# Per-engine counters for the transposed-weight copies, and the GPSIMD wait/issue pattern in the weight split and softmax normalisation

A Trainium2 kernel in raw Bass, reviewed for correctness before it was run.

## The reference

~~~python
import numpy as np
import jax
import jax.numpy as jnp
def _softmax(x, axis=-1):
    return jax.nn.softmax(x, axis=axis)
def _gelu(x):
    return jax.nn.gelu(x, approximate=True)
def _silu(x):
    return jax.nn.silu(x)
def _sigmoid(x):
    return jax.nn.sigmoid(x)
def _layernorm(x, axis=-1, eps=1e-05):
    m = jnp.mean(x, axis=axis, keepdims=True)
    v = jnp.var(x, axis=axis, keepdims=True)
    return (x - m) / jnp.sqrt(v + eps)
def _scatter_add(tgt, idx, src, axis=0):
    return tgt.at[idx].add(src)
def _segment_sum(src, seg, n):
    return jax.ops.segment_sum(src, seg, n)
kernel_name = 'mk_xattn_ffn_d1_seqx_r8_9e84fe'
def setup_inputs(seed: int=0):
    np.random.seed(seed)
    _w = jnp.asarray
    def _rec_inputs():
        import jax
        import jax.numpy as jnp
        _rk = jax.random.key(seed)
        x = -0.0003929 + 0.9999 * jax.random.normal(jax.random.fold_in(_rk, 1), (4, 256, 256), jnp.float32)
        _lenS = 256 - jax.random.randint(jax.random.fold_in(_rk, 7), (4,), 0, max(1, 256 // 4) + 1, jnp.int32)
        _lenS2 = 256 - jax.random.randint(jax.random.fold_in(_rk, 8), (4,), 0, max(1, 256 // 4) + 1, jnp.int32)
        _ctx_1024P = jax.random.normal(jax.random.fold_in(_rk, 11), (4, 16, 128), jnp.float32)
        _ctx_1024c = jax.random.dirichlet(jax.random.fold_in(_rk, 511), 0.3 * jnp.ones((16,), jnp.float32), (4, 256))
        _ctx_1024t = jnp.einsum('bsk,bkd->bsd', _ctx_1024c, _ctx_1024P)
        _ctx_1024t = _ctx_1024t * jax.lax.rsqrt(jnp.mean(jnp.square(_ctx_1024t)) + 1e-12) * 0.953939
        ctx_1024 = 0.000227908 + 0.99994 * (_ctx_1024t + 0.3 * jax.random.normal(jax.random.fold_in(_rk, 611), (4, 256, 128), jnp.float32))
        return (x, ctx_1024)
    x, ctx_1024 = _rec_inputs()
    def _L0_xattn_setup():
        import jax, jax.numpy as jnp
        import numpy as np
        EPS = 1e-05
        def rmsnorm(x, g, eps=EPS):
            var = jnp.mean(jnp.square(x), axis=-1, keepdims=True)
            return x * jax.lax.rsqrt(var + eps) * g
        key = jax.random.key(seed)
        ks = jax.random.split(key, 8)
        B, Sq, Skv = (2, 512, 64)
        dim, cdim, H, D = (256, 128, 16, 128)
        inner = H * D
        s = lambda f: 1.0 / np.sqrt(f)
        return {'hidden_states': jax.random.normal(ks[0], (B, Sq, dim), jnp.float32), 'encoder_hidden_states': jax.random.normal(ks[1], (B, Skv, cdim), jnp.float32), 'Wq': jax.random.normal(ks[2], (dim, inner), jnp.float32) * s(dim), 'Wk': jax.random.normal(ks[3], (cdim, inner), jnp.float32) * s(cdim), 'Wv': jax.random.normal(ks[4], (cdim, inner), jnp.float32) * s(cdim), 'Wo': jax.random.normal(ks[5], (inner, dim), jnp.float32) * s(inner), 'gq': jnp.ones((D,), jnp.float32), 'gk': jnp.ones((D,), jnp.float32)}
    _L0_xattn_all = _L0_xattn_setup()
    _L0_xattn_in = {k: v for k, v in _L0_xattn_all.items() if k in ('Wq', 'Wk', 'Wv', 'Wo', 'gq', 'gk')}
    del _L0_xattn_all
    def _L0_ffn_setup():
        import jax, jax.numpy as jnp
        import numpy as np
        DIM = 256
        HIDDEN = 1024
        GROUP = 64
        def _ternary_weight(w, group_size):
            wb = w.astype(jnp.bfloat16)
            wg = wb.reshape(-1, group_size)
            scale = jnp.clip(jnp.mean(jnp.abs(wg), axis=-1, keepdims=True), 1e-08, None)
            q = jnp.clip(jnp.round(wg / scale), -1.0, 1.0)
            qs = (q * scale).reshape(w.shape).astype(w.dtype)
            return w + jax.lax.stop_gradient(qs - w)
        def _rms_norm(x):
            eps = jnp.asarray(jnp.finfo(x.dtype).eps, x.dtype)
            ms = jnp.mean(jnp.square(x), axis=-1, keepdims=True)
            return x * jax.lax.rsqrt(ms + eps)
        key = jax.random.key(seed)
        k_x, k_fc, k_proj = jax.random.split(key, 3)
        x = jax.random.normal(k_x, (4, 512, DIM), dtype=jnp.float32)
        W_fc = jax.random.normal(k_fc, (HIDDEN, DIM), dtype=jnp.float32) / np.sqrt(DIM)
        W_proj = jax.random.normal(k_proj, (DIM, HIDDEN), dtype=jnp.float32) / np.sqrt(HIDDEN)
        return {'x': x, 'W_fc': W_fc, 'W_proj': W_proj}
    _L0_ffn_all = _L0_ffn_setup()
    _L0_ffn_in = {k: v for k, v in _L0_ffn_all.items() if k in ('W_fc', 'W_proj')}
    del _L0_ffn_all
    return {'x': x, 'ctx_1024': ctx_1024, 'L0_xattn_Wq': _L0_xattn_in['Wq'], 'L0_xattn_Wk': _L0_xattn_in['Wk'], 'L0_xattn_Wv': _L0_xattn_in['Wv'], 'L0_xattn_Wo': _L0_xattn_in['Wo'], 'L0_xattn_gq': _L0_xattn_in['gq'], 'L0_xattn_gk': _L0_xattn_in['gk'], 'L0_ffn_W_fc': _L0_ffn_in['W_fc'], 'L0_ffn_W_proj': _L0_ffn_in['W_proj']}
def reference(x, ctx_1024, L0_xattn_Wq, L0_xattn_Wk, L0_xattn_Wv, L0_xattn_Wo, L0_xattn_gq, L0_xattn_gk, L0_ffn_W_fc, L0_ffn_W_proj):
    import jax
    import jax.numpy as jnp
    def _L0_xattn_ref(hidden_states, encoder_hidden_states, Wq, Wk, Wv, Wo, gq, gk):
        import jax, jax.numpy as jnp
        import numpy as np
        EPS = 1e-05
        def rmsnorm(x, g, eps=EPS):
            var = jnp.mean(jnp.square(x), axis=-1, keepdims=True)
            return x * jax.lax.rsqrt(var + eps) * g
        B, Sq, _ = hidden_states.shape
        Skv = encoder_hidden_states.shape[1]
        D = gq.shape[0]
        H = Wq.shape[1] // D
        scale = 1.0 / np.sqrt(D)
        q = (hidden_states @ Wq).reshape(B, Sq, H, D)
        k = (encoder_hidden_states @ Wk).reshape(B, Skv, H, D)
        v = (encoder_hidden_states @ Wv).reshape(B, Skv, H, D)
        q = rmsnorm(q, gq)
        k = rmsnorm(k, gk)
        scores = jnp.einsum('bqhd,bkhd->bhqk', q, k) * scale
        attn = jax.nn.softmax(scores, axis=-1)
        out = jnp.einsum('bhqk,bkhd->bqhd', attn, v)
        out = out.reshape(B, Sq, H * D)
        return out @ Wo
    def _L0_ffn_ref(x, W_fc, W_proj):
        import jax, jax.numpy as jnp
        import numpy as np
        DIM = 256
        HIDDEN = 1024
        GROUP = 64
        def _ternary_weight(w, group_size):
            wb = w.astype(jnp.bfloat16)
            wg = wb.reshape(-1, group_size)
            scale = jnp.clip(jnp.mean(jnp.abs(wg), axis=-1, keepdims=True), 1e-08, None)
            q = jnp.clip(jnp.round(wg / scale), -1.0, 1.0)
            qs = (q * scale).reshape(w.shape).astype(w.dtype)
            return w + jax.lax.stop_gradient(qs - w)
        def _rms_norm(x):
            eps = jnp.asarray(jnp.finfo(x.dtype).eps, x.dtype)
            ms = jnp.mean(jnp.square(x), axis=-1, keepdims=True)
            return x * jax.lax.rsqrt(ms + eps)
        w1 = _ternary_weight(W_fc, GROUP)
        h = jnp.einsum('bsd,hd->bsh', x, w1)
        h = jnp.square(jax.nn.relu(h))
        hn = _rms_norm(h)
        w2 = _ternary_weight(W_proj, GROUP)
        return jnp.einsum('bsh,dh->bsd', hn, w2)
    x = x + _L0_xattn_ref(_layernorm(x, axis=-1), ctx_1024, L0_xattn_Wq, L0_xattn_Wk, L0_xattn_Wv, L0_xattn_Wo, L0_xattn_gq, L0_xattn_gk)
    x = x + _L0_ffn_ref(_layernorm(x, axis=-1), L0_ffn_W_fc, L0_ffn_W_proj)
    return x
_drawn_inputs = setup_inputs
def setup_inputs(seed=0):
    import zlib
    import numpy as np
    out = dict(_drawn_inputs(seed))
    spreads = {'L0_xattn_gq': (1.0, 0.2), 'L0_xattn_gk': (1.0, 0.2)}
    factors = {}
    for name, (base, spread) in spreads.items():
        noise = np.random.default_rng([zlib.crc32(name.encode()), seed]).standard_normal(out[name].shape)
        drawn = base * np.exp(spread * noise) if base else spread * noise
        out[name] = jnp.asarray(drawn.astype(out[name].dtype))
    for name, factor in factors.items():
        out[name] = (out[name] * factor).astype(out[name].dtype)
    return out
~~~

## The kernel before

This version failed with a semaphore race:

~~~text
SemaphoreRace: DVE (I-2041) waits for semaphore $132 s_wtc >= 2, which can be met by Activation (I-393) (incremented it to 2) and also by Activation (I-393) (incremented it to 2), Activation (I-396) (incremented it to 4): on hardware the wait may pass after either.
~~~

~~~python
import concourse.bass as bass
from concourse import mybir
from contextlib import ExitStack
def xattn_ffn(nc, x, ctx, Wq, Wk, Wv, Wo, gq, gk, W_fc, W_proj, out):
    f32 = mybir.dt.float32
    f32r = mybir.dt.float32r
    bf16 = mybir.dt.bfloat16
    ALU = mybir.AluOpType
    ACT = mybir.ActivationFunctionType
    AX = mybir.AxisListType
    P = 128
    B, SQ, DIM = x.shape
    SKV, CD = ctx.shape[1:]
    D = gq.shape[0]
    H = Wq.shape[1] // D
    HID = W_fc.shape[0]
    GROUP = 64
    TOK = B * SQ
    NT = TOK // P
    KC = DIM // P
    HT = HID // P
    HALF = TOK // 2
    QT = SQ // P
    KT = SKV // P
    T4 = HALF // P
    STEPS = 2 * H
    NG = KC * HID // GROUP
    EPS = 1e-5
    EPS_F = 2.0 ** -23
    CLIP = 1.00117176771164e-08
    x_v = x.rearrange("b (t p) d -> p (b t) d", p=P)
    ctx_v = ctx.rearrange("b (t p) d -> p (b t) d", p=P)
    out_v = out.rearrange("b (t p) d -> p (b t) d", p=P)
    es = ExitStack()
    with es:
        def sb(name, shape, dt=f32):
            return es.enter_context(nc.sbuf_tensor(name, shape, dt))
        def sem(name):
            return es.enter_context(nc.semaphore(name))
        xt = sb("xt", [P, NT, DIM])
        ct = sb("ct", [P, NT, CD])
        Wr = sb("Wr", [P, H, KC + 1, D])
        Wvr = sb("Wvr", [P, H, D])
        Wor = sb("Wor", [P, H, DIM])
        gqt = sb("gqt", [P, 1])
        gkt = sb("gkt", [P, 1])
        gg = sb("gg", [P, 1])
        fcr = sb("fcr", [P, HT * DIM])
        pjr = sb("pjr", [P, KC * HID])
        ident = sb("ident", [P, P])
        identb = sb("identb", [P, P], bf16)
        ones = sb("ones", [P, 1])
        mhalf = sb("mhalf", [P, NT])
        stats = sb("stats", [P, NT, 6])
        mv = sb("mv", [P, NT, 2])
        lnv = sb("lnv", [P, NT])
        rstd = sb("rstd", [P, NT])
        xn = sb("xn", [P, NT, DIM])
        xTh = sb("xTh", [P, KC, TOK], f32r)
        xTl = sb("xTl", [P, KC, TOK], f32r)
        cTh = sb("cTh", [P, TOK], f32r)
        cTl = sb("cTl", [P, TOK], f32r)
        ch = sb("ch", [P, NT, CD], f32r)
        cl = sb("cl", [P, NT, CD], f32r)
        WvT = xn[:, :, :].rearrange("p t d -> p (t d)").rearrange("p (h c) -> p h c", h=H)
        WWh = sb("WWh", [P, H, DIM], f32r)
        WWl = sb("WWl", [P, H, DIM], f32r)
        wbits = Wvr[:, :, :].rearrange("p h d -> p (h d)").bitcast(bf16)
        wb = wbits[:, 0:NG * GROUP].rearrange("p (n k) -> p n k", k=GROUP)
        neg = wbits[:, NG * GROUP:2 * NG * GROUP].rearrange("p (n k) -> p n k", k=GROUP)
        w1b = sb("w1b", [P, HT, DIM], bf16)
        w2b = sb("w2b", [P, KC, HID], bf16)
        gsum = sb("gsum", [P, NG])
        gsc = sb("gsc", [P, NG], bf16)
        gth = sb("gth", [P, 2, NG])
        w1T = sb("w1T", [P, KC, HID], f32r)
        w2T = sb("w2T", [P, HT, DIM], f32r)
        Wsh = sb("Wsh", [P, KC + 1, D], f32r)
        Wsl = sb("Wsl", [P, KC + 1, D], f32r)
        ksq = sb("ksq", [P, T4, D])
        ssk = sb("ssk", [P, T4])
        kv = sb("kv", [P, T4])
        rk = sb("rk", [P, T4])
        kn = sb("kn", [P, T4, D])
        kh = sb("kh", [P, HALF], f32r)
        kl = sb("kl", [P, HALF], f32r)
        qsq = sb("qsq", [P, HALF])
        qh = sb("qh", [P, HALF], f32r)
        ql = sb("ql", [P, HALF], f32r)
        qv = sb("qv", [P, T4])
        fq = sb("fq", [P, T4])
        mx = [sb(f"mx{b}", [P, QT]) for b in range(2)]
        nb = [sb(f"nb{b}", [P, QT]) for b in range(2)]
        su = [sb(f"su{b}", [P, QT]) for b in range(2)]
        rs = [sb(f"rs{b}", [P, QT]) for b in range(2)]
        Pr = [sb(f"Pr{b}", [P, QT, SKV]) for b in range(2)]
        PTh = sb("PTh", [P, KT, SQ], f32r)
        PTl = sb("PTl", [P, KT, SQ], f32r)
        Oh = [sb(f"Oh{b}", [P, SQ], f32r) for b in range(2)]
        Ol = [sb(f"Ol{b}", [P, SQ], f32r) for b in range(2)]
        flat3 = "p a b -> p (a b)"
        hr = [Pr[0][:, :, :].rearrange(flat3), Pr[1][:, :, :].rearrange(flat3)]
        hs = [kn[:, :, :].rearrange(flat3), ksq[:, :, :].rearrange(flat3)]
        h4 = [qsq, sb("h41", [P, HALF])]
        fv = sb("fv", [P, NT])
        fr = sb("fr", [P, NT])
        yo = xn
        def bank(name):
            return es.enter_context(nc.psum_tensor(name, [P, 512], f32))
        bA = bank("bA")
        bB = bank("bB")
        bS = [bank("bS0"), bank("bS1")]
        bPT = bank("bPT")
        bO = bank("bO")
        bY = [bank("bY0"), bank("bY1")]
        turn_banks = [bS[0], bS[1], bPT, bO, bY[0], bY[1]]
        s_x = sem("s_x"); s_c = sem("s_c"); s_g = sem("s_g"); s_w = [sem(f"s_w{n}") for n in range(2)]
        s_wv = sem("s_wv"); s_wo = sem("s_wo"); s_fc = sem("s_fc"); s_pj = sem("s_pj")
        s_out = sem("s_out")
        s_const0 = sem("s_const0"); s_const = sem("s_const")
        s_mh = sem("s_mh"); s_gg = sem("s_gg")
        s_st = sem("s_st"); s_mv = sem("s_mv"); s_lnv = sem("s_lnv"); s_rstd = sem("s_rstd"); s_xn = sem("s_xn")
        s_turn = sem("s_turn")
        s_th = sem("s_th"); s_tl = sem("s_tl")
        s_ch = sem("s_ch"); s_cl = sem("s_cl")
        s_wvT = sem("s_wvT"); s_wvc = sem("s_wvc")
        s_ww = sem("s_ww"); s_wwh = sem("s_wwh"); s_wwl = sem("s_wwl")
        s_tern = sem("s_tern"); s_wb = sem("s_wb")
        s_wt = sem("s_wt"); s_wtc = sem("s_wtc")
        k_done = sem("k_done"); q_done = sem("q_done"); kt_done = sem("kt_done"); ssq_done = sem("ssq_done")
        s_done = [sem("s_done0"), sem("s_done1")]
        pt_done = sem("pt_done"); av_done = sem("av_done"); y_done = sem("y_done")
        ksq_done = sem("ksq_done"); qsq_done = sem("qsq_done"); qh_done = sem("qh_done")
        pth_done = sem("pth_done"); kh_done = sem("kh_done"); oh_done = sem("oh_done")
        exp_done = [sem("exp_done0"), sem("exp_done1")]
        red_done = sem("red_done"); kv_done = sem("kv_done"); kn_done = sem("kn_done"); ql_done = sem("ql_done")
        ptl_done = sem("ptl_done"); kl_done = sem("kl_done"); ol_done = sem("ol_done"); qv_done = sem("qv_done")
        mx_done = [sem("mx_done0"), sem("mx_done1")]
        nb_done = [sem("nb_done0"), sem("nb_done1")]
        rec_done = [sem("rec_done0"), sem("rec_done1")]
        rk_done = sem("rk_done"); fq_done = sem("fq_done"); ws_hi = sem("ws_hi"); ws_done = sem("ws_done")
        pn_done = [sem("pn_done0"), sem("pn_done1")]
        x1_done = sem("x1_done")
        f1_done = sem("f1_done"); hr_done = sem("hr_done"); hs_done = sem("hs_done")
        sh_done = sem("sh_done"); sl_done = sem("sl_done"); h4_done = sem("h4_done")
        f2_done = sem("f2_done"); fv_done = sem("fv_done"); fr_done = sem("fr_done"); yo_done = sem("yo_done")
        WWsteps = H // 2
        TURNS_LN = KC * TOK // 512
        TURNS_C = TOK // 512
        sTh = WWh[:, :, :].rearrange("p h d -> p (h d)").rearrange("p (j t) -> p j t", j=HT)
        sTl = WWl[:, :, :].rearrange("p h d -> p (h d)").rearrange("p (j t) -> p j t", j=HT)
        h_banks = [bA, bB, bS[0]]
        f_banks = [[bY[0], bY[1]], [bS[1], bPT]]
        block = es.enter_context(nc.Block())
        @block.sync
        def _(sp):
            HH = 4
            sp.dma_start(ct[:, :, :], ctx_v).then_inc(s_c, 16)
            sp.dma_start(xt[:, :, :], x_v).then_inc(s_x, 16)
            for n, (a, b) in enumerate(((0, HH), (HH, H))):
                sp.dma_start(Wr[:, a:b, KC, :], Wk[:, a * D:b * D].rearrange("p (h d) -> p h d", d=D)).then_inc(s_w[n], 16)
                for c in range(KC):
                    sp.dma_start(Wr[:, a:b, c, :],
                                 Wq[c * P:(c + 1) * P, a * D:b * D].rearrange("p (h d) -> p h d", d=D)).then_inc(s_w[n], 16)
                if n == 0:
                    sp.dma_start(Wvr[:, :, :], Wv.rearrange("p (h d) -> p h d", d=D)).then_inc(s_wv, 16)
                    sp.dma_start(Wor[:, :, :], Wo.rearrange("(h p) n -> p h n", p=P)).then_inc(s_wo, 16)
            sp.dma_start(fcr[:, :].rearrange("p (j d) -> p j d", j=HT),
                         W_fc.rearrange("(j p) d -> p j d", p=P)).then_inc(s_fc, 16)
            sp.dma_start(pjr[:, :].rearrange("p (t h) -> p t h", t=KC),
                         W_proj.rearrange("(t p) h -> p t h", p=P)).then_inc(s_pj, 16)
            for n in range(4):
                sp.wait_ge(yo_done, n + 1)
                sp.dma_start(out_v[:, 2 * n:2 * n + 2, :], yo[:, 2 * n:2 * n + 2, :]).then_inc(s_out, 16)
            sp.wait_ge(s_out, 64)
        @block.gpsimd
        def _(gp):
            gp.memset(mhalf[:, :], -0.5).then_inc(s_mh, 1)
            gp.memset(ones[:, :], 1.0).then_inc(s_const, 1)
            gp.memset(ident[:, :], 0.0).then_inc(s_const0, 1)
            gp.memset(identb[:, :], 0.0).then_inc(s_const0, 1)
            gp.wait_ge(s_const0, 2)
            for m in (ident, identb):
                gp.affine_select(out=m[:, :], in_=m[:, :], compare_op=ALU.not_equal, fill=1.0,
                                 base=0, pattern=[[-1, P]], channel_multiplier=1).then_inc(s_const, 1)
            gp.wait_ge(s_mh, 1)
            def split_w(n, h):
                if not isinstance(n, int) or n >= 1:
                    gp.wait_ge(q_done, n)
                gp.tensor_copy(Wsh[:, :, :], Wr[:, h, :, :]).then_inc(ws_hi, 1)
                gp.wait_ge(ws_hi, n + 1)
                gp.wait_ge(s_mh, 1)
                gp.tensor_tensor(Wsl[:, :, :], Wr[:, h, :, :], Wsh[:, :, :].bitcast(f32),
                                 ALU.subtract).then_inc(ws_done, 1)
            def norm(n, b):
                gp.wait_ge(rec_done[b], n + 1)
                gp.wait_ge(s_mh, 1)
                for t in range(QT):
                    last = gp.tensor_scalar(Pr[b][:, t, :], Pr[b][:, t, :], rs[b][:, t:t + 1], 1.0,
                                            ALU.mult, ALU.mult)
                last.then_inc(pn_done[b], 1)
            def rsqrt_k(n):
                gp.wait_ge(kv_done, n + 1)
                gp.tensor_tensor(rk[:, :], kv[:, :], mhalf[:, 0:T4], ALU.pow).then_inc(rk_done, 1)
            def rsqrt_q(n):
                gp.wait_ge(qv_done, n + 1)
                gp.tensor_tensor(fq[:, :], qv[:, :], mhalf[:, 0:T4], ALU.pow).then_inc(fq_done, 1)
            gp.wait_ge(s_w[0], 48)
            split_w(0, 0)
            gp.wait_ge(s_lnv, 1)
            gp.tensor_tensor(rstd[:, :], lnv[:, :], mhalf[:, :], ALU.pow).then_inc(s_rstd, 1)
            rsqrt_k(0)
            split_w(1, 1)
            rsqrt_q(0)
            norm(0, 0)
            gp.wait_ge(s_w[1], 48)
            def body(i, h2, ahead=True, split=True):
                if ahead:
                    rsqrt_k(i + 1)
                norm(i, 1)
                if split:
                    split_w(i + 2, h2)
                if ahead:
                    rsqrt_q(i + 1)
                    norm(i + 1, 0)
            with gp.Fori(0, H - 2) as i:
                body(i, i + 2)
            body(H - 2, 0)
            body(H - 1, 1)
            with gp.Fori(H, STEPS - 2) as i:
                body(i, i + 2 - H)
            body(STEPS - 2, 0, split=False)
            body(STEPS - 1, 0, ahead=False, split=False)
            for g in range(2):
                gp.wait_ge(s_lnv, 2 + g)
                gp.tensor_tensor(rstd[:, g * T4:(g + 1) * T4], lnv[:, g * T4:(g + 1) * T4], mhalf[:, 0:T4],
                                 ALU.pow).then_inc(s_rstd, 1)
            for g in range(2):
                for j in range(HT):
                    m = g * HT + j
                    gp.wait_ge(hs_done, m + 1)
                    if m >= 2:
                        gp.wait_ge(f2_done, m - 1)
                    gp.tensor_tensor(h4[m % 2][:, :], hs[m % 2][:, :], hs[m % 2][:, :], ALU.mult).then_inc(h4_done, 1)
                gp.wait_ge(fv_done, g + 1)
                gp.tensor_tensor(fr[:, g * T4:(g + 1) * T4], fv[:, g * T4:(g + 1) * T4], mhalf[:, 0:T4],
                                 ALU.pow).then_inc(fr_done, 1)
        @block.scalar
        def _(act):
            act.dma_start(gqt[:, :], gq.rearrange("(p o) -> p o", o=1)).then_inc(s_g, 16)
            act.dma_start(gkt[:, :], gk.rearrange("(p o) -> p o", o=1)).then_inc(s_g, 16)
            act.wait_ge(s_c, 16)
            act.activation(ch[:, :, :], ct[:, :, :], ACT.Copy).then_inc(s_ch, 1)
            for n in range(TURNS_C + TURNS_LN):
                act.wait_ge(s_turn, n + 1)
                if n < TURNS_C:
                    dst = cTh[:, n * 512:(n + 1) * 512]
                else:
                    c, g = divmod(n - TURNS_C, 2)
                    dst = xTh[:, c, g * 512:(g + 1) * 512]
                act.activation(dst, turn_banks[n][:, :], ACT.Copy).then_inc(s_th, 1)
            def sq_k(n):
                act.wait_ge(k_done, n + 1)
                if not isinstance(n, int) or n >= 1:
                    act.wait_ge(kv_done, n)
                act.activation(ksq[:, :, :].rearrange("p t d -> p (t d)"), bB[:, :], ACT.Square).then_inc(ksq_done, 1)
            def q_parts(n):
                act.wait_ge(q_done, n + 1)
                act.activation(qsq[:, :], bA[:, :], ACT.Square).then_inc(qsq_done, 1)
                act.activation(qh[:, :], bA[:, :], ACT.Copy).then_inc(qh_done, 1)
            def pt_hi(i, b):
                act.wait_ge(pt_done, 2 * i + b + 1)
                act.activation(PTh[:, :, :].rearrange("p k q -> p (k q)"), bPT[:, :], ACT.Copy).then_inc(pth_done, 1)
            def k_hi(n):
                act.wait_ge(kt_done, n + 1)
                act.activation(kh[:, :], bB[:, :], ACT.Copy, scale=gg[:, 0:1]).then_inc(kh_done, 1)
            def o_hi(i, b):
                act.wait_ge(av_done, 2 * i + b + 1)
                act.activation(Oh[b][:, :], bO[:, b * SQ:(b + 1) * SQ], ACT.Copy).then_inc(oh_done, 1)
            def exps(n, b):
                act.wait_ge(nb_done[b], n + 1)
                for t in range(QT):
                    last = act.activation(Pr[b][:, t, :], bS[b][:, t * SKV:(t + 1) * SKV], ACT.Exp,
                                          bias=nb[b][:, t:t + 1], scale=fq[:, QT * b + t:QT * b + t + 1],
                                          accum_out=su[b][:, t:t + 1])
                last.then_inc(exp_done[b], 1)
            sq_k(0)
            q_parts(0)
            for n in range(H // 4):
                act.wait_ge(s_wvT, n + 1)
                act.activation(WvT[:, 4 * n:4 * n + 4, :].rearrange("p h c -> p (h c)"),
                               turn_banks[n][:, :], ACT.Copy).then_inc(s_wvc, 1)
            for n in range(WWsteps):
                act.wait_ge(s_ww, n + 1)
                act.activation(WWh[:, 2 * n:2 * n + 2, :].rearrange("p h d -> p (h d)"),
                               turn_banks[2 + n % 4][:, :], ACT.Copy).then_inc(s_wwh, 1)
            act.wait_ge(s_gg, 1)
            k_hi(0)
            exps(0, 0)
            exps(0, 1)
            def body(i, ahead=True):
                if ahead:
                    sq_k(i + 1)
                    q_parts(i + 1)
                pt_hi(i, 0)
                if ahead:
                    k_hi(i + 1)
                o_hi(i, 0)
                pt_hi(i, 1)
                if ahead:
                    exps(i + 1, 0)
                o_hi(i, 1)
                if ahead:
                    exps(i + 1, 1)
            with act.Fori(0, STEPS - 1) as i:
                body(i)
            body(STEPS - 1, ahead=False)
            for n in range(8):
                act.wait_ge(s_wt, n + 1)
                if n % 2 == 0:
                    if n < 4:
                        dst = w1T[:, n // 2, (n % 2) * 512:(n % 2 + 1) * 512]
                    else:
                        dst = w2T[:, 2 * (n - 4):2 * (n - 4) + 2, :].rearrange("p j d -> p (j d)")
                    act.activation(dst, turn_banks[n % 4][:, :].bitcast(bf16)[:, 0:512], ACT.Copy).then_inc(s_wtc, 1)
            for n in range(TURNS_LN):
                act.wait_ge(s_turn, TURNS_C + TURNS_LN + n + 1)
                g, c = divmod(n, 2)
                act.activation(xTh[:, c, g * 512:(g + 1) * 512], turn_banks[n][:, :], ACT.Copy).then_inc(s_th, 1)
            for m in range(2 * HT):
                act.wait_ge(f1_done, m + 1)
                act.activation(hr[m % 2][:, :], h_banks[m % 3][:, :], ACT.Relu).then_inc(hr_done, 1)
                act.wait_ge(hr_done, m + 1)
                if m >= 2:
                    act.wait_ge(sl_done, m - 1)
                    act.wait_ge(h4_done, m - 1)
                act.activation(hs[m % 2][:, :], hr[m % 2][:, :], ACT.Square).then_inc(hs_done, 1)
        @block.tensor
        def _(pe):
            def three(dst, sth, stl, mvh, mvl, start, stop, **kw):
                pe.matmul(dst, sth, mvh, start=start, stop=False, **kw)
                pe.matmul(dst, sth, mvl, start=False, stop=False, **kw)
                return pe.matmul(dst, stl, mvh, start=False, stop=stop, **kw)
            pe.wait_ge(s_const, 3)
            pe.wait_ge(s_c, 16)
            for n in range(TURNS_C):
                for t in range(4):
                    last = pe.transpose(turn_banks[n][:, t * P:(t + 1) * P], ct[:, 4 * n + t, :], ident[:, :])
                last.then_inc(s_turn, 1)
            pe.wait_ge(s_xn, 1)
            for n in range(TURNS_LN):
                c, g = divmod(n, 2)
                for t in range(4):
                    last = pe.transpose(turn_banks[TURNS_C + n][:, t * P:(t + 1) * P],
                                        xn[:, 4 * g + t, c * P:(c + 1) * P], ident[:, :])
                last.then_inc(s_turn, 1)
            def keys(n, g):
                pe.wait_ge(ws_done, n + 1)
                if not isinstance(n, int) or n >= 1:
                    pe.wait_ge(kl_done, n)
                for t in range(T4):
                    s = slice(g * HALF + t * P, g * HALF + (t + 1) * P)
                    last = three(bB[:, t * D:(t + 1) * D], cTh[:, s], cTl[:, s], Wsh[:, KC, :], Wsl[:, KC, :], True, True)
                last.then_inc(k_done, 1)
            def queries(n, g):
                if not isinstance(n, int) or n >= 1:
                    pe.wait_ge(qv_done, n)
                s = slice(g * HALF, (g + 1) * HALF)
                for c in range(KC):
                    last = three(bA[:, :], Wsh[:, c, :], Wsl[:, c, :], xTh[:, c, s], xTl[:, c, s], c == 0, c == KC - 1)
                last.then_inc(q_done, 1)
            def turn_p(i, b):
                pe.wait_ge(pn_done[b], i + 1)
                if not isinstance(i, int) or i + b >= 1:
                    pe.wait_ge(ptl_done, 2 * i + b)
                for t in range(QT):
                    for k in range(KT):
                        last = pe.transpose(bPT[:, k * SQ + t * P:k * SQ + (t + 1) * P],
                                            Pr[b][:, t, k * P:(k + 1) * P], ident[:, :])
                last.then_inc(pt_done, 1)
            def turn_k(n):
                pe.wait_ge(kn_done, n + 1)
                for t in range(T4):
                    last = pe.transpose(bB[:, t * P:(t + 1) * P], kn[:, t, :], ident[:, :])
                last.then_inc(kt_done, 1)
            def project(i, b, h, start):
                pe.wait_ge(ol_done, 2 * i + b + 1)
                for t in range(QT):
                    s = slice(t * P, (t + 1) * P)
                    last = three(bY[b][:, t * DIM:(t + 1) * DIM], Oh[b][:, s], Ol[b][:, s],
                                 WWh[:, h, :], WWl[:, h, :], start and t == 0, False, skip_group_check=True)
                last.then_inc(y_done, 1)
            def attend(i, b, g):
                pe.wait_ge(ptl_done, 2 * i + b + 1)
                for k in range(KT):
                    t = (2 * g + b) * KT + k
                    last = three(bO[:, b * SQ:(b + 1) * SQ], ch[:, t, :], cl[:, t, :],
                                 PTh[:, k, :], PTl[:, k, :], k == 0, k == KT - 1)
                last.then_inc(av_done, 1)
            def sums_q(n):
                pe.wait_ge(qsq_done, n + 1)
                pe.wait_ge(ql_done, n + 1)
                for t in range(T4):
                    last = pe.matmul(bA[:, t:t + 1], qsq[:, t * P:(t + 1) * P], ones[:, :], start=True, stop=True)
                last.then_inc(ssq_done, 1)
            def scores(n, b):
                pe.wait_ge(kl_done, n + 1)
                if not isinstance(n, int) or n >= 1:
                    pe.wait_ge(exp_done[b], n)
                m = slice(b * SKV, (b + 1) * SKV)
                for t in range(QT):
                    s = slice(b * SQ + t * P, b * SQ + (t + 1) * P)
                    last = three(bS[b][:, t * SKV:(t + 1) * SKV], qh[:, s], ql[:, s], kh[:, m], kl[:, m], True, True)
                last.then_inc(s_done[b], 1)
            pe.wait_ge(s_tl, TURNS_C)
            keys(0, 0)
            pe.wait_ge(s_tl, TURNS_C + TURNS_LN)
            queries(0, 0)
            pe.wait_ge(s_wv, 16)
            for n in range(H // 4):
                for t in range(4):
                    last = pe.transpose(turn_banks[n][:, t * P:(t + 1) * P], Wvr[:, 4 * n + t, :], ident[:, :])
                last.then_inc(s_wvT, 1)
            pe.wait_ge(s_wo, 16)
            for n in range(WWsteps):
                pe.wait_ge(s_wvc, n // 2 + 1 if n >= 4 else 4)
                if n >= 4:
                    pe.wait_ge(s_wwl, n - 3)
                for t in range(2):
                    last = pe.matmul(turn_banks[2 + n % 4][:, t * DIM:(t + 1) * DIM], WvT[:, 2 * n + t, :],
                                     Wor[:, 2 * n + t, :], start=True, stop=True)
                last.then_inc(s_ww, 1)
            turn_k(0)
            sums_q(0)
            scores(0, 0)
            scores(0, 1)
            pe.wait_ge(s_wwl, WWsteps)
            pe.wait_ge(s_cl, 1)
            def body(i, g, gn, h, hp, first=False, second=False, ahead=True, before=True):
                if ahead:
                    keys(i + 1, gn)
                    queries(i + 1, gn)
                turn_p(i, 0)
                if before:
                    project(i - 1, 1, hp, second)
                if ahead:
                    turn_k(i + 1)
                attend(i, 0, g)
                turn_p(i, 1)
                if ahead:
                    sums_q(i + 1)
                    scores(i + 1, 0)
                attend(i, 1, g)
                if first and g == 1:
                    pe.wait_ge(x1_done, 1)
                project(i, 0, h, first)
                if ahead:
                    scores(i + 1, 1)
            for g in range(2):
                f = g * H
                body(f, g, g, 0, H - 1, first=True, before=g == 1)
                if g == 1:
                    pe.wait_ge(x1_done, 2)
                body(f + 1, g, g, 1, 0, second=True)
                with pe.Fori(f + 2, f + H - 1) as i:
                    body(i, g, g, i - f, i - f - 1)
                body(f + H - 1, g, 1, H - 1, H - 2, ahead=g == 0)
            project(STEPS - 1, 1, H - 1, False)
            pe.wait_ge(s_tern, 10)
            for n in range(8):
                if n >= 4:
                    pe.wait_ge(s_wtc, n - 3)
                dst = turn_banks[n % 4][:, :].bitcast(bf16)
                for t in range(4):
                    if n < 4:
                        src = w1b[:, (n % 2) * 4 + t, (n // 2) * P:(n // 2 + 1) * P]
                    else:
                        j, c = 2 * (n - 4) + t // 2, t % 2
                        src = w2b[:, c, j * P:(j + 1) * P]
                    last = pe.transpose(dst[:, t * P:(t + 1) * P], src, identb[:, :])
                last.then_inc(s_wt, 1)
            pe.wait_ge(s_wtc, 8)
            for n in range(TURNS_LN):
                g, c = divmod(n, 2)
                pe.wait_ge(s_xn, 2 + g)
                for t in range(4):
                    last = pe.transpose(turn_banks[n][:, t * P:(t + 1) * P],
                                        xn[:, 4 * g + t, c * P:(c + 1) * P], ident[:, :])
                last.then_inc(s_turn, 1)
            def up(m):
                g, j = divmod(m, HT)
                if j == 0:
                    pe.wait_ge(s_tl, TURNS_C + TURNS_LN + 2 * (g + 1) if m else TURNS_C + 2 * TURNS_LN)
                if m >= 3:
                    pe.wait_ge(hr_done, m - 2)
                s = slice(g * HALF, (g + 1) * HALF)
                for c in range(KC):
                    w = w1T[:, c, j * P:(j + 1) * P]
                    pe.matmul(h_banks[m % 3][:, :], w, xTh[:, c, s], start=c == 0, stop=False)
                    last = pe.matmul(h_banks[m % 3][:, :], w, xTl[:, c, s], start=False, stop=c == KC - 1)
                last.then_inc(f1_done, 1)
            def down(m):
                g, j = divmod(m, HT)
                pe.wait_ge(sl_done, m + 1)
                for t in range(T4):
                    dst = f_banks[g][t // 2][:, (t % 2) * DIM:(t % 2 + 1) * DIM]
                    s = slice(t * P, (t + 1) * P)
                    for part in (sTh, sTl):
                        pe.matmul(dst, part[:, j, s], w2T[:, j, :], start=j == 0 and t % 2 == 0 and part is sTh,
                                  stop=False, skip_group_check=True)
                pe.wait_ge(h4_done, m + 1)
                for t in range(T4):
                    col = g * T4 + t
                    last = pe.matmul(bO[:, col:col + 1], h4[m % 2][:, t * P:(t + 1) * P], ones[:, :],
                                     start=j == 0 and t == 0, stop=False, skip_group_check=True)
                last.then_inc(f2_done, 1)
            up(0)
            up(1)
            for m in range(2 * HT):
                if m + 2 < 2 * HT:
                    up(m + 2)
                down(m)
        @block.vector
        def _(dve):
            dve.wait_ge(s_g, 32)
            dve.tensor_tensor(gg[:, :], gqt[:, :], gkt[:, :], ALU.mult).then_inc(s_gg, 1)
            def layernorm(tiles, call):
                a, b = tiles
                for t in range(a, b):
                    last = dve.bn_stats(stats[:, t, :], xt[:, t, :])
                last.then_inc(s_st, 1)
                dve.wait_ge(s_st, call)
                for t in range(a, b):
                    last = dve.bn_aggr(mv[:, t, :], stats[:, t, :])
                last.then_inc(s_mv, 1)
                dve.wait_ge(s_mv, call)
                dve.tensor_scalar(lnv[:, a:b], mv[:, a:b, 1], EPS, None, ALU.add).then_inc(s_lnv, 1)
                dve.wait_ge(s_rstd, call)
                for t in range(a, b):
                    last = dve.tensor_scalar(xn[:, t, :], xt[:, t, :], mv[:, t, 0:1], rstd[:, t:t + 1],
                                             ALU.subtract, ALU.mult)
                last.then_inc(s_xn, 1)
            def low(dst, src, hi):
                return dve.tensor_tensor(dst, src, hi.bitcast(f32), ALU.subtract)
            dve.wait_ge(s_x, 16)
            layernorm((0, NT), 1)
            dve.wait_ge(s_ch, 1)
            low(cl[:, :, :], ct[:, :, :], ch[:, :, :]).then_inc(s_cl, 1)
            for n in range(TURNS_C + TURNS_LN):
                dve.wait_ge(s_th, n + 1)
                if n < TURNS_C:
                    s = slice(n * 512, (n + 1) * 512)
                    low(cTl[:, s], turn_banks[n][:, :], cTh[:, s]).then_inc(s_tl, 1)
                else:
                    c, g = divmod(n - TURNS_C, 2)
                    s = slice(g * 512, (g + 1) * 512)
                    low(xTl[:, c, s], turn_banks[n][:, :], xTh[:, c, s]).then_inc(s_tl, 1)
            def var_k(n):
                dve.wait_ge(ksq_done, n + 1)
                dve.tensor_reduce(ssk[:, :], ksq[:, :, :], AX.X, ALU.add).then_inc(red_done, 1)
                dve.wait_ge(red_done, n + 1)
                dve.tensor_scalar(kv[:, :], ssk[:, :], 1.0 / D, EPS, ALU.mult, ALU.add).then_inc(kv_done, 1)
            def norm_k(n):
                dve.wait_ge(rk_done, n + 1)
                dve.tensor_tensor(kn[:, :, :], bB[:, :].rearrange("p (t d) -> p t d", t=T4),
                                  rk[:, :].unsqueeze(2).broadcast_to([P, T4, D]), ALU.mult).then_inc(kn_done, 1)
            def q_lo(n):
                dve.wait_ge(qh_done, n + 1)
                low(ql[:, :], bA[:, :], qh[:, :]).then_inc(ql_done, 1)
            def pt_lo(i, b):
                dve.wait_ge(pth_done, 2 * i + b + 1)
                low(PTl[:, :, :].rearrange("p k q -> p (k q)"), bPT[:, :],
                    PTh[:, :, :].rearrange("p k q -> p (k q)")).then_inc(ptl_done, 1)
            def k_lo(n):
                dve.wait_ge(kh_done, n + 1)
                dve.scalar_tensor_tensor(kl[:, :], bB[:, :], gg[:, 0:1], kh[:, :].bitcast(f32),
                                         ALU.mult, ALU.subtract).then_inc(kl_done, 1)
            def o_lo(i, b):
                dve.wait_ge(oh_done, 2 * i + b + 1)
                low(Ol[b][:, :], bO[:, b * SQ:(b + 1) * SQ], Oh[b][:, :]).then_inc(ol_done, 1)
            def var_q(n):
                dve.wait_ge(ssq_done, n + 1)
                dve.tensor_scalar(qv[:, :], bA[:, 0:T4], EPS * D, None, ALU.add).then_inc(qv_done, 1)
            def maxes(n, b):
                dve.wait_ge(s_done[b], n + 1)
                dve.tensor_reduce(mx[b][:, :], bS[b][:, :].rearrange("p (t k) -> p t k", t=QT), AX.X,
                                  ALU.max).then_inc(mx_done[b], 1)
                dve.wait_ge(mx_done[b], n + 1)
                dve.wait_ge(fq_done, n + 1)
                dve.scalar_tensor_tensor(nb[b][:, :], mx[b][:, :], -1.0, fq[:, QT * b:QT * (b + 1)],
                                         ALU.mult, ALU.mult).then_inc(nb_done[b], 1)
            def recip(n, b):
                dve.wait_ge(exp_done[b], n + 1)
                dve.reciprocal(rs[b][:, :], su[b][:, :]).then_inc(rec_done[b], 1)
            var_k(0)
            norm_k(0)
            q_lo(0)
            for n in range(WWsteps):
                dve.wait_ge(s_wwh, n + 1)
                s = slice(2 * n, 2 * n + 2)
                low(WWl[:, s, :].rearrange("p h d -> p (h d)"), turn_banks[2 + n % 4][:, :],
                    WWh[:, s, :].rearrange("p h d -> p (h d)")).then_inc(s_wwl, 1)
            k_lo(0)
            var_q(0)
            maxes(0, 0)
            maxes(0, 1)
            recip(0, 0)
            for n, (raw, loaded, dst) in enumerate(((fcr, s_fc, w1b), (pjr, s_pj, w2b))):
                t0 = 5 * n
                dve.wait_ge(loaded, 16)
                if n:
                    dve.wait_ge(s_tern, t0)
                if n == 0:
                    dve.wait_ge(s_wvT, H // 4)
                dve.tensor_copy(wbits[:, 0:NG * GROUP], raw[:, :]).then_inc(s_wb, 1)
                dve.wait_ge(s_wb, 2 * n + 1)
                dve.tensor_reduce(gsum[:, :], wb[:, :, :], AX.X, ALU.add,
                                  apply_absolute_value=True).then_inc(s_tern, 1)
                dve.wait_ge(s_tern, t0 + 1)
                dve.tensor_scalar(gsc[:, :], gsum[:, :], 1.0 / GROUP, CLIP, ALU.mult, ALU.max).then_inc(s_tern, 1)
                dve.wait_ge(s_tern, t0 + 2)
                dve.tensor_scalar(gth[:, 0, :], gsc[:, :], 257.0 / 512.0, None, ALU.mult)
                dve.tensor_scalar(gth[:, 1, :], gsc[:, :], -257.0 / 512.0, None, ALU.mult).then_inc(s_tern, 1)
                dve.wait_ge(s_tern, t0 + 3)
                shape = [P, NG, GROUP]
                flat = dst[:, :, :].rearrange("p a b -> p (a b)").rearrange("p (n k) -> p n k", k=GROUP)
                dve.tensor_tensor(flat, wb[:, :, :], gth[:, 0, :].unsqueeze(2).broadcast_to(shape), ALU.is_gt)
                dve.tensor_tensor(neg[:, :, :], wb[:, :, :], gth[:, 1, :].unsqueeze(2).broadcast_to(shape),
                                  ALU.is_lt).then_inc(s_tern, 1)
                dve.wait_ge(s_tern, t0 + 4)
                dve.tensor_tensor(flat, flat, neg[:, :, :], ALU.subtract).then_inc(s_wb, 1)
                dve.wait_ge(s_wb, 2 * n + 2)
                dve.tensor_tensor(flat, flat, gsc[:, :].unsqueeze(2).broadcast_to(shape),
                                  ALU.mult).then_inc(s_tern, 1)
            def body(i, ahead=True, evac=None):
                if ahead:
                    var_k(i + 1)
                recip(i, 1)
                if ahead:
                    norm_k(i + 1)
                    q_lo(i + 1)
                pt_lo(i, 0)
                if ahead:
                    k_lo(i + 1)
                o_lo(i, 0)
                pt_lo(i, 1)
                if ahead:
                    var_q(i + 1)
                    maxes(i + 1, 0)
                o_lo(i, 1)
                if ahead:
                    maxes(i + 1, 1)
                    recip(i + 1, 0)
            def residual(g, b):
                dve.wait_ge(y_done, 2 * (g * H + H - 1) + b + 1)
                t = T4 * g + QT * b
                dst = xt[:, t:t + QT, :].rearrange("p t d -> p (t d)")
                dve.tensor_tensor(dst, bY[b][:, :], dst, ALU.add).then_inc(x1_done, 1)
            with dve.Fori(0, H - 1) as i:
                body(i)
            body(H - 1)
            residual(0, 0)
            var_k(H + 1)
            recip(H, 1)
            norm_k(H + 1)
            q_lo(H + 1)
            residual(0, 1)
            pt_lo(H, 0)
            k_lo(H + 1)
            o_lo(H, 0)
            pt_lo(H, 1)
            var_q(H + 1)
            maxes(H + 1, 0)
            o_lo(H, 1)
            maxes(H + 1, 1)
            recip(H + 1, 0)
            with dve.Fori(H + 1, STEPS - 1) as i:
                body(i)
            body(STEPS - 1, ahead=False)
            residual(1, 0)
            residual(1, 1)
            for n in range(8):
                dve.wait_ge(s_wt, n + 1)
                dve.wait_ge(s_wtc, n)
                if n % 2 == 1:
                    if n < 4:
                        dst = w1T[:, n // 2, (n % 2) * 512:(n % 2 + 1) * 512]
                    else:
                        dst = w2T[:, 2 * (n - 4):2 * (n - 4) + 2, :].rearrange("p j d -> p (j d)")
                    dve.tensor_copy(dst, turn_banks[n % 4][:, :].bitcast(bf16)[:, 0:512]).then_inc(s_wtc, 1)
            dve.wait_ge(x1_done, 4)
            for g in range(2):
                layernorm((g * T4, (g + 1) * T4), 2 + g)
            for n in range(TURNS_LN):
                dve.wait_ge(s_th, TURNS_C + TURNS_LN + n + 1)
                g, c = divmod(n, 2)
                s = slice(g * 512, (g + 1) * 512)
                low(xTl[:, c, s], turn_banks[n][:, :], xTh[:, c, s]).then_inc(s_tl, 1)
            def finish(g):
                dve.wait_ge(f2_done, HT * (g + 1))
                dve.tensor_scalar(fv[:, g * T4:(g + 1) * T4], bO[:, g * T4:(g + 1) * T4], 1.0 / HID, EPS_F,
                                  ALU.mult, ALU.add).then_inc(fv_done, 1)
                dve.wait_ge(fr_done, g + 1)
                for t in range(T4):
                    src = f_banks[g][t // 2][:, (t % 2) * DIM:(t % 2 + 1) * DIM]
                    n = g * T4 + t
                    last = dve.scalar_tensor_tensor(yo[:, n, :], src, fr[:, n:n + 1], xt[:, n, :], ALU.mult, ALU.add)
                    if t % 2:
                        last.then_inc(yo_done, 1)
            for m in range(2 * HT):
                g, j = divmod(m, HT)
                dve.wait_ge(hs_done, m + 1)
                if g == 1:
                    dve.wait_ge(f2_done, j + 1)
                dve.tensor_copy(sTh[:, j, :], hs[m % 2][:, :]).then_inc(sh_done, 1)
                dve.wait_ge(sh_done, m + 1)
                low(sTl[:, j, :], hs[m % 2][:, :], sTh[:, j, :]).then_inc(sl_done, 1)
                if m == HT:
                    finish(0)
            finish(1)
_INS = ['x', 'ctx_1024', 'L0_xattn_Wq', 'L0_xattn_Wk', 'L0_xattn_Wv', 'L0_xattn_Wo', 'L0_xattn_gq', 'L0_xattn_gk',
        'L0_ffn_W_fc', 'L0_ffn_W_proj']
def kernel(**inputs):
    import numpy as np
    import concourse.bacc as bacc
    from concourse import mybir
    from concourse.bass_utils import run_bass_kernel_spmd
    nc = bacc.Bacc("TRN2", target_bir_lowering=False, num_devices=1)
    arrays, args = {}, []
    for name in _INS:
        a = np.ascontiguousarray(inputs[name])
        arrays[f"in_{name}"] = a
        args.append(nc.dram_tensor(f"in_{name}", a.shape, mybir.dt.from_np(a.dtype), kind="ExternalInput").ap())
    args.append(nc.dram_tensor("out", arrays["in_x"].shape, mybir.dt.float32, kind="ExternalOutput").ap())
    xattn_ffn(nc, *args)
    r = run_bass_kernel_spmd(nc, [arrays], core_ids=[0])
    return r.results[0]["out"]
~~~

## The change

The ternary FFN weights are transposed through four PSUM banks, which ScalarE and VectorE evacuate alternately. The change gives each evacuating engine its own semaphore, so that every TensorE wait names exactly one engine's copies, and it drops VectorE's wait on the shared count. On GPSIMD, the dummy wait on `s_mh` that separated a real wait from the following instruction becomes an increment of a private semaphore, `s_own`.

~~~diff
--- before.py
+++ after.py
@@ -117,17 +117,17 @@
         s_x = sem("s_x"); s_c = sem("s_c"); s_g = sem("s_g"); s_w = [sem(f"s_w{n}") for n in range(2)]
         s_wv = sem("s_wv"); s_wo = sem("s_wo"); s_fc = sem("s_fc"); s_pj = sem("s_pj")
         s_out = sem("s_out")
         s_const0 = sem("s_const0"); s_const = sem("s_const")
-        s_mh = sem("s_mh"); s_gg = sem("s_gg")
+        s_own = sem("s_own"); s_mh = sem("s_mh"); s_gg = sem("s_gg")
         s_st = sem("s_st"); s_mv = sem("s_mv"); s_lnv = sem("s_lnv"); s_rstd = sem("s_rstd"); s_xn = sem("s_xn")
         s_turn = sem("s_turn")
         s_th = sem("s_th"); s_tl = sem("s_tl")
         s_ch = sem("s_ch"); s_cl = sem("s_cl")
         s_wvT = sem("s_wvT"); s_wvc = sem("s_wvc")
         s_ww = sem("s_ww"); s_wwh = sem("s_wwh"); s_wwl = sem("s_wwl")
         s_tern = sem("s_tern"); s_wb = sem("s_wb")
-        s_wt = sem("s_wt"); s_wtc = sem("s_wtc")
+        s_wt = sem("s_wt"); s_wtc = [sem("s_wtc0"), sem("s_wtc1")]
         k_done = sem("k_done"); q_done = sem("q_done"); kt_done = sem("kt_done"); ssq_done = sem("ssq_done")
         s_done = [sem("s_done0"), sem("s_done1")]
         pt_done = sem("pt_done"); av_done = sem("av_done"); y_done = sem("y_done")
         ksq_done = sem("ksq_done"); qsq_done = sem("qsq_done"); qh_done = sem("qh_done")
@@ -188,14 +188,14 @@
                 if not isinstance(n, int) or n >= 1:
                     gp.wait_ge(q_done, n)
                 gp.tensor_copy(Wsh[:, :, :], Wr[:, h, :, :]).then_inc(ws_hi, 1)
                 gp.wait_ge(ws_hi, n + 1)
-                gp.wait_ge(s_mh, 1)
+                gp.sem_inc(s_own, 1)
                 gp.tensor_tensor(Wsl[:, :, :], Wr[:, h, :, :], Wsh[:, :, :].bitcast(f32),
                                  ALU.subtract).then_inc(ws_done, 1)
             def norm(n, b):
                 gp.wait_ge(rec_done[b], n + 1)
-                gp.wait_ge(s_mh, 1)
+                gp.sem_inc(s_own, 1)
                 for t in range(QT):
                     last = gp.tensor_scalar(Pr[b][:, t, :], Pr[b][:, t, :], rs[b][:, t:t + 1], 1.0,
                                             ALU.mult, ALU.mult)
                 last.then_inc(pn_done[b], 1)
@@ -321,9 +321,9 @@
                     if n < 4:
                         dst = w1T[:, n // 2, (n % 2) * 512:(n % 2 + 1) * 512]
                     else:
                         dst = w2T[:, 2 * (n - 4):2 * (n - 4) + 2, :].rearrange("p j d -> p (j d)")
-                    act.activation(dst, turn_banks[n % 4][:, :].bitcast(bf16)[:, 0:512], ACT.Copy).then_inc(s_wtc, 1)
+                    act.activation(dst, turn_banks[n % 4][:, :].bitcast(bf16)[:, 0:512], ACT.Copy).then_inc(s_wtc[0], 1)
             for n in range(TURNS_LN):
                 act.wait_ge(s_turn, TURNS_C + TURNS_LN + n + 1)
                 g, c = divmod(n, 2)
                 act.activation(xTh[:, c, g * 512:(g + 1) * 512], turn_banks[n][:, :], ACT.Copy).then_inc(s_th, 1)
@@ -468,9 +468,9 @@
             project(STEPS - 1, 1, H - 1, False)
             pe.wait_ge(s_tern, 10)
             for n in range(8):
                 if n >= 4:
-                    pe.wait_ge(s_wtc, n - 3)
+                    pe.wait_ge(s_wtc[n % 2], (n - 4) // 2 + 1)
                 dst = turn_banks[n % 4][:, :].bitcast(bf16)
                 for t in range(4):
                     if n < 4:
                         src = w1b[:, (n % 2) * 4 + t, (n // 2) * P:(n // 2 + 1) * P]
@@ -478,9 +478,10 @@
                         j, c = 2 * (n - 4) + t // 2, t % 2
                         src = w2b[:, c, j * P:(j + 1) * P]
                     last = pe.transpose(dst[:, t * P:(t + 1) * P], src, identb[:, :])
                 last.then_inc(s_wt, 1)
-            pe.wait_ge(s_wtc, 8)
+            for q in s_wtc:
+                pe.wait_ge(q, 4)
             for n in range(TURNS_LN):
                 g, c = divmod(n, 2)
                 pe.wait_ge(s_xn, 2 + g)
                 for t in range(4):
@@ -680,15 +681,14 @@
             residual(1, 0)
             residual(1, 1)
             for n in range(8):
                 dve.wait_ge(s_wt, n + 1)
-                dve.wait_ge(s_wtc, n)
                 if n % 2 == 1:
                     if n < 4:
                         dst = w1T[:, n // 2, (n % 2) * 512:(n % 2 + 1) * 512]
                     else:
                         dst = w2T[:, 2 * (n - 4):2 * (n - 4) + 2, :].rearrange("p j d -> p (j d)")
-                    dve.tensor_copy(dst, turn_banks[n % 4][:, :].bitcast(bf16)[:, 0:512]).then_inc(s_wtc, 1)
+                    dve.tensor_copy(dst, turn_banks[n % 4][:, :].bitcast(bf16)[:, 0:512]).then_inc(s_wtc[1], 1)
             dve.wait_ge(x1_done, 4)
             for g in range(2):
                 layernorm((g * T4, (g + 1) * T4), 2 + g)
             for n in range(TURNS_LN):
~~~

## The check

The check is the build for the chip, then a run in the instruction-level simulator with its race detector on. The run must end, and the outputs must be finite and agree with the reference within bounds. The ways it can end:

A. it passes
B. a data race: two accesses to the same memory (SBUF, PSUM or DRAM) that nothing orders, a PSUM bank conflict among them
C. a semaphore race: a wait that different increments can meet, or an increment or clear that is not ordered with a wait and can change what the wait sees
D. deadlock or hang: instructions wait on each other for ever, whether the build finds the cycle, the simulator stops, or the run times out
E. NaN or inf turns up in an output or on the way
F. wrong values: finite, but they differ from the reference by more than the check allows
G. a read of memory that was never written or still holds another tile's data, or an access out of bounds
H. the build refuses the kernel: no space, an operand or instruction that the hardware rules do not allow, or a check of the builder such as low-precision accumulation
I. the chip stops the program with an error

## The review, before the run

**The split semaphore.** ScalarE increments `s_wtc[0]` for n = 0, 2, 4, 6. VectorE increments `s_wtc[1]` for n = 1, 3, 5, 7. Each semaphore has one in-order producer and ends at 4.

TensorE reuses banks under `pe.wait_ge(s_wtc[n % 2], (n - 4) // 2 + 1)`:
- n=4 needs ScalarE's first copy (`bS0`).
- n=5 needs VectorE's first copy (`bS1`).
- n=6 needs ScalarE's second copy (`bPT`).
- n=7 needs VectorE's second copy (`bO`).

Each value names the copy that frees that bank. The closing `for q in s_wtc: pe.wait_ge(q, 4)` covers all eight copies, so `w1T`, `w2T` and banks 0..3 are settled before the layernorm transposes.

**The dropped VectorE wait.** `dve.wait_ge(s_wtc, n)` protected no data. VectorE reads banks 1 and 3, ScalarE reads 0 and 2, and `s_wt` orders both after TensorE. The two engines write disjoint slices. There is no cycle: n=5 waits only for VectorE's n=1, which needs `s_wt >= 2`.

**First use of the four banks.** The last attention readers are ordered by `ol_done` 64, `ptl_done` 64 and the `exp_done` → `rec_done` → `pn_done` chain.

**`s_own`.** It receives 32 + 64 = 96 increments, and nothing waits on it. The real waits, `ws_hi` and `rec_done[b]`, still precede the reads in the same queue. `mhalf` keeps its earlier `gp.wait_ge(s_mh, 1)`. Two more semaphores make about 83, under the 256 on the core, of which some are reserved.

**Second layernorm.** `x1_done` 4 covers the residual. `s_st`, `s_mv`, `s_lnv`, `s_rstd` and `s_xn` run 2 then 3. `s_turn`, `s_th` and `s_tl` run 7..10, and `up(0)` waits for `s_tl` 10. That also frees `bS0`, `bS1`, `bPT` and `bO`. `bY` is free through `s_xn`, which follows `residual(1, 1)`.

**FFN up.** `h_banks[m % 3]` is reused after `hr_done` m-2, which is the Relu of m-3. `hs[m % 2]` is rewritten after `sl_done` and `h4_done` reach m-1. `h4[m % 2]` is rewritten after `f2_done` m-1. All three counts match.

**FFN down, the doubtful bank.** `bO` holds the sums of both halves. `finish(0)` reads `bO[:, 0:4]` while `down(8)` will write column 4 with `start=True`. TensorE has no direct wait on `fv_done`, which looks like a collision; the Trainium skill's PSUM page says disjoint columns of one bank still collide.

The order comes through GPSIMD. After m=7 it executes `gp.wait_ge(fv_done, g + 1)` before computing h4 for m=8, and TensorE waits for `h4_done` 9 before touching `bO`. The read is therefore finished. The products go to `bY` for g=0 and `bS1`/`bPT` for g=1, so those reads do not collide either.

`finish(0)` cannot deadlock: `down(7)` needs `sl_done` 8 and `h4_done` 8, both available before it.

**PSUM accumulation.** In each product bank only the first matmul has `start=True`. The second half of the bank then finds clear bits and overwrites. In `bO`, the g=1 start clears bits only after columns 0..3 have been read.

**Aliases.** `sTh`/`sTl` overlay `WWh`/`WWl` after `y_done` 64. They are reused for g=1 after `f2_done` j+1. `yo` overlays `xn` after its transposes have been consumed, and `yo_done` reaches 4, matching the four output DMAs.

**Layouts and numerics.** `w1T` flattens to (n%2)·512 + t·128 + p. `w2T` flattens to j·256 + c·128 + p. The 257/512 threshold is the bf16 midpoint above 0.5. h4/HID + 2^-23 matches the reference RMS.

**Least trusted place.** `gp.sem_inc(s_own, 1)` is a builder call used nowhere else here, on a semaphore without a reader. The FFN tail follows the point of the earlier failure and may not have been exercised.

Chances: A 0.78, B 0.05, C 0.05, D 0.02, E 0.01, F 0.03, G 0.01, H 0.04, I 0.01.

Forecast: A.

## The result

The version passed the check.

## Why

The version passed, so the build took it and no race was reported.

**The transposed-weight copies decide it.** The earlier run failed on `s_wtc >= 2`, a wait on VectorE. The only VectorE wait on that semaphore with value 2 is trip n = 2 of `dve.wait_ge(s_wtc, n)`. ScalarE and VectorE both incremented that count and nothing held ScalarE's later copies back until VectorE's earlier ones were done, so a value of 2 did not say whose copies were in it.

The same ambiguity reached data. TensorE's old wait at n = 5 was `pe.wait_ge(s_wtc, n - 3)`, value 2. ScalarE's copies of n = 0 and n = 2 could supply both counts while VectorE was still reading `bS1` for n = 1. TensorE would then overwrite that bank. This follows from the code; the earlier run names only the VectorE wait.

Now ScalarE alone increments `s_wtc[0]` and VectorE alone `s_wtc[1]`, each four times and in queue order. The wait `pe.wait_ge(s_wtc[n % 2], (n - 4) // 2 + 1)` gives:
- n = 4: first ScalarE copy, `bS0`.
- n = 5: first VectorE copy, `bS1`.
- n = 6: second ScalarE copy, `bPT`.
- n = 7: second VectorE copy, `bO`.

Without the `+ 1`, n = 4 and n = 5 would wait for 0 and could write over unread banks (not run).

**The dropped VectorE wait.** The two engines read different banks and write disjoint slices of `w1T` and `w2T`. `dve.wait_ge(s_wt, n + 1)` still orders each copy after its transposes.

The old wait did carry one thing indirectly. At n = 7 it asked for 7 increments, which by count are all four of ScalarE's and VectorE's first three. So ScalarE's copies came before the later layernorm and its `s_xn`. That path, which the old `pe.wait_ge(s_wtc, 8)` duplicated for TensorE, is gone. ScalarE's last two copies are now ordered before the layernorm transposes by `for q in s_wtc:` with `pe.wait_ge(q, 4)`. If that loop covered only `s_wtc[1]`, TensorE could overwrite `bS0` or `bPT` while ScalarE still read them (not run).

**GPSIMD.** `gp.sem_inc(s_own, 1)` replaces a wait on `s_mh`, which an earlier wait in the same queue had already satisfied. The waits that carry the data remain: `gp.wait_ge(ws_hi, n + 1)` before `Wsh` is read back, and `gp.wait_ge(rec_done[b], n + 1)` before `Pr` is scaled. Nothing waits on `s_own`, so its 32 + 64 increments can satisfy no wait early.

**The FFN tail.** `finish(0)` reads `bO[:, 0:4]` before TensorE starts column 4. GPSIMD passes `gp.wait_ge(fv_done, g + 1)` before it makes h4 for m = 8, and TensorE waits `pe.wait_ge(h4_done, m + 1)`. If GPSIMD took that wait after m = 8, a TensorE write and a VectorE read could meet in one bank (not run).

**Not settled.** No run separates the two halves of the change. Whether the `s_own` lines matter, or whether the old `s_mh` waits would also have passed with the split, was not run. The earlier run reported one race, which does not show that the rest of that version was clean.

## On a chip

The Trainium skill's PSUM page says the chip does not arbitrate when two engines touch one bank and quadrant together, so a run there rests on the same semaphore chains as the simulator pass. That page also says a sequencer-only increment is no sign that engine work has completed; by the code this is harmless for `s_own`, which nothing waits on. How closely float32r products, the GPSIMD `pow` and the ScalarE Exp table match the reference on silicon is settled by no run shown.

## The review in hindsight

The forecast was right. The deciding step was "Each semaphore has one in-order producer and ends at 4", followed by naming, for n = 4 to 7, the copy and the bank behind each wait value. Together with the removal of the VectorE wait that the earlier run named, that closes the reported race. Tracing `bO` through `fv_done` and `h4_done` closed the most plausible remaining bank conflict.

There is one small omission. The review says `dve.wait_ge(s_wtc, n)` "protected no data". That is true of VectorE's own accesses, but the wait also placed ScalarE's copies ahead of `s_xn`, and through it ahead of TensorE's layernorm transposes into the banks, an order that the old `pe.wait_ge(s_wtc, 8)` carried as well. The conclusion holds because the review also cites the closing wait on both semaphores, yet it does not say that for ScalarE's last two copies this wait now carries the order alone.

It also does not work out that the old shared count could let TensorE overwrite `bS1` at n = 5, which would have shown why the split matters beyond the report. The distrust of `gp.sem_inc` was reasonable for a call used nowhere else in the kernel, and the build accepted it.

## What to carry to other kernels

When two unordered engines increment one semaphore, a threshold below the total count need not say whose work is done; give each producer its own semaphore and recompute every wait value for the exact copy that frees each bank. When such a wait is removed, look beyond the engine that held it: list which later waits relied on it indirectly, and find the line that carries that order now. Check that waits cover both producers before the shared banks or the copied results are used again.
